# A change to a kernel

A Trainium2 kernel in raw Bass. Each change is traced through the code before it is run; then its result is given, and at the end why.

## The inputs

The reference program's inputs, by name, type and shape:

~~~text
x: float32 [2, 512, 512]
ctx_1024: float32 [2, 1024, 256]
mask_BxS2_bf1: bool [2, 1024]
L0_attn_W_in: float32 [512, 512]
L0_attn_W_out: float32 [512, 512]
L0_attn_log_A: float32 [32, 16]
L0_attn_W_dt: float32 [32, 512]
L0_attn_b_dt: float32 [32]
L0_xattn_Wq: float32 [512, 2048]
L0_xattn_Wk: float32 [256, 1024]
L0_xattn_Wv: float32 [256, 1024]
L0_xattn_Wo: float32 [2048, 512]
L0_ffn_norm1_w: float32 [512]
L0_ffn_norm2_w: float32 [512]
L0_ffn_wq: float32 [512, 2048]
L0_ffn_wk: float32 [512, 512]
L0_ffn_wv: float32 [512, 512]
L0_ffn_wo: float32 [2048, 512]
L0_ffn_gate_w: float32 [512, 8]
L0_ffn_w1: float32 [8, 512, 1024]
L0_ffn_w3: float32 [8, 512, 1024]
L0_ffn_w2: float32 [8, 1024, 512]
~~~

## The kernel

This version passes the check below. Parts that the changes do not touch are left out, as marked.

~~~python
from contextlib import ExitStack
import concourse.bass as bass
import numpy as np
from concourse import mybir
F32 = mybir.dt.float32
F16 = mybir.dt.float16
U8 = mybir.dt.uint8
U32 = mybir.dt.uint32
I32 = mybir.dt.int32
ALU = mybir.AluOpType
ACT = mybir.ActivationFunctionType
AX_X = mybir.AxisListType.X
P = 128
B, S, D = 2, 512, 512
T = B * S
NT = T // P
TPB = S // P
DC = D // P
S2, DCTX = 1024, 256
HD = 128
EPS = 1e-5
# ... lines 22 to 27 left out
CTL = CAP // P
# ... lines 29 to 45 left out
def split_banks(nc, sem, jobs, bank, ident, name):
    tr_done, hi_done, lo_done = sem(name + "_tr_done"), sem(name + "_hi_done"), sem(name + "_lo_done")
    nb = len(bank)
    def pe_job(pe, n):
        wait, blocks, _, _ = jobs[n]
# ... lines 51 to 56 left out
    def act_job(act, n):
        _, _, hi, _ = jobs[n]
        act.wait_ge(tr_done, n + 1)
        nc.scalar.copy(hi[0], hi[1](bank[n % nb])).then_inc(hi_done, 1)
    def dve_job(dve, n):
        _, _, hi, lo = jobs[n]
        dve.wait_ge(hi_done, n + 1)
        nc.vector.tensor_tensor(lo[0], lo[1](bank[n % nb]), hi[0], ALU.subtract).then_inc(lo_done, 1)
    return pe_job, act_job, dve_job, lo_done
def phase_ssm(nc, X, XT, CT, XG, x, ctxt, mask, W_in, W_out, log_A, W_dt, b_dt, consts, rope_in):
    identF, causal, maskb, flag, ropeC, ropeS = consts
    with ExitStack() as st:
# ... lines 69 to 73 left out
        win = sb("win", [P, DC, D], F32)
        wout = sb("wout", [P, DC, D], F32)
        wdt = sb("wdt", [32, D], F32)
        winT = sb("winT", [P, 2, DC, D], F16)
        woutT = sb("woutT", [P, 2, DC, D], F16)
# ... lines 79 to 97 left out
        tables_in, w_in, c_in, small_in = sem("tables_in"), sem("w_in"), sem("c_in"), sem("small_in")
# ... lines 99 to 110 left out
        jobs = []
        for k in range(DC):
            jobs.append(((w_in, 16), [(win[:, m, k * P:(k + 1) * P], m * P, P, P) for m in range(DC)],
                         (winT[:, 0, k, :], whole), (winT[:, 1, k, :], whole)))
        for i in range(NT):
            as4 = lambda ap: ap[:, :].rearrange("p (k t) -> p k t", k=DC)
            jobs.append(((x_in[i // TPB], 16), [(X[:, i, k * P:(k + 1) * P], k * P, P, P) for k in range(DC)],
                         (XT[:, 0, :, i * P:(i + 1) * P], as4), (XT[:, 1, :, i * P:(i + 1) * P], as4)))
        as_dt = lambda ap: ap[:, 0:DC * 32].rearrange("p (k h) -> p k h", k=DC)
        jobs.append(((w_in, 32), [(wdt[:, k * P:(k + 1) * P], k * 32, 32, P) for k in range(DC)],
                     (wdtT[:, 0, :, :], as_dt), (wdtT[:, 1, :, :], as_dt)))
        first_jobs = len(jobs)
        late = []
        for k in range(DC):
            late.append(((w_in, 48), [(wout[:, m, k * P:(k + 1) * P], m * P, P, P) for m in range(DC)],
# ... lines 126 to 132 left out
        tr_pe, tr_act, tr_dve, tr_lo = split_banks(nc, sem, jobs, bank[0:4], identF, "first")
# ... lines 134 to 136 left out
        def _(sp):
            sp.dma_start(win[:], W_in.rearrange("(m p) d -> p m d", p=P)).then_inc(w_in, 16)
            for b in range(B):
                sp.dma_start(X[:, b * TPB:(b + 1) * TPB, :], x[b].rearrange("(t p) d -> p t d", p=P)).then_inc(x_in[b], 16)
            sp.wait_ge(w_in, 16)
            sp.dma_start(wdt[:], W_dt).then_inc(w_in, 16)
            sp.wait_ge(w_in, 32)
            sp.dma_start(wout[:], W_out.rearrange("(m p) d -> p m d", p=P)).then_inc(w_in, 16)
# ... lines 145 to 157 left out
        def _(pool):
# ... lines 159 to 168 left out
            pool.wait_ge(tr_lo, first_jobs)
# ... lines 170 to 173 left out
        def _(pe):
            pe.wait_ge(ident_done, 1)
            for n in range(len(jobs)):
                tr_pe(pe, n)
            pe.wait_ge(tr_lo, first_jobs)
# ... lines 179 to 215 left out
        def _(act):
# ... lines 217 to 221 left out
            for n in range(len(jobs)):
                tr_act(act, n)
# ... lines 224 to 232 left out
            for n in range(2 * DC):
                m = n % DC
                act.wait_ge(z_ready, n + 1)
                act.wait_ge(zb_done, n + 1)
                if n >= 2:
                    act.wait_ge(dt_done, n - 1)
                nc.scalar.activation(za[:, n % 2, :], bank[n % 2][:, :], ACT.Abs, bias=bdt[:, m:m + 1]).then_inc(za_abs, 1)
                act.wait_ge(za_abs, n + 1)
                nc.scalar.activation(za[:, n % 2, :], za[:, n % 2, :], ACT.Exp, scale=-1.0).then_inc(za_exp, 1)
                act.wait_ge(za_exp, n + 1)
                nc.scalar.activation(za[:, n % 2, :], za[:, n % 2, :], ACT.Ln, bias=1.0).then_inc(za_ln, 1)
                act.wait_ge(dt_done, n + 1)
                act.wait_ge(negA_done, 1)
                if n >= 2:
                    act.wait_ge(scan_done, n - 1)
                nc.scalar.activation(dec[:, n % 2, :], dtb[:, n % 2, :], ACT.Exp, scale=negA[:, m:m + 1]).then_inc(dec_done, 1)
                act.wait_ge(scan_done, n + 1)
                nc.scalar.copy(YST[:, 0, m, (n // DC) * S:(n // DC + 1) * S], ys[:, n % 2, :]).then_inc(ys_hi, 1)
        @block.vector
        def _(dve):
            for n in range(len(jobs)):
                tr_dve(dve, n)
            for n in range(2 * DC):
                m, b = n % DC, n // DC
                dve.wait_ge(xp_hi, n + 1)
                dve.wait_ge(xp_f32, n + 1)
                nc.vector.tensor_tensor(XPT[:, 1, m, b * S:(b + 1) * S], xp[:, m, b * S:(b + 1) * S],
                                        XPT[:, 0, m, b * S:(b + 1) * S], ALU.subtract).then_inc(xp_lo, 1)
            for n in range(len(late)):
                late_dve(dve, n)
            dve.wait_ge(tables_in, 48)
            nc.vector.tensor_scalar(maskb[:].rearrange("p b s -> p (b s)"), mask_in[:], -1.0, -NEG, ALU.add,
                                    ALU.mult).then_inc(maskb_done, 1)
            for b in range(B):
                last = nc.vector.tensor_reduce(anyv[:, b:b + 1], mask_in[:, b * S2:(b + 1) * S2], AX_X, ALU.max)
            last.then_inc(any_done, 1)
            dve.wait_ge(any_done, 1)
            nc.vector.tensor_scalar(flag[:], anyv[:], PSCALE, None, ALU.mult).then_inc(flag_done, 1)
            dve.wait_ge(expA_done, 1)
            nc.vector.tensor_scalar(negA[:], logA[:], -1.0, None, ALU.mult).then_inc(negA_done, 1)
            for n in range(2 * DC):
                m, b = n % DC, n // DC
                dve.wait_ge(z_ready, n + 1)
                if n >= 1:
                    dve.wait_ge(scan_done, n)
                nc.vector.tensor_scalar(zb[:, n % 2, :], bank[n % 2][:, :], bdt[:, m:m + 1], 0.0, ALU.add,
                                        ALU.max).then_inc(zb_done, 1)
                dve.wait_ge(zb_done, n + 1)
                dve.wait_ge(za_ln, n + 1)
                if n >= 2:
                    dve.wait_ge(dec_done, n - 1)
                nc.vector.tensor_tensor(dtb[:, n % 2, :], zb[:, n % 2, :], za[:, n % 2, :], ALU.add).then_inc(dt_done, 1)
                dve.wait_ge(dec_done, n + 1)
                if n >= 2:
                    dve.wait_ge(ys_lo, n - 1)
                    dve.wait_ge(ys_hi, n - 1)
                nc.vector.tensor_tensor_scan(ys[:, n % 2, :], dec[:, n % 2, :], xp[:, m, b * S:(b + 1) * S], 0.0,
                                             ALU.mult, ALU.add).then_inc(scan_done, 1)
                dve.wait_ge(ys_hi, n + 1)
                nc.vector.tensor_tensor(YST[:, 1, m, b * S:(b + 1) * S], ys[:, n % 2, :],
                                        YST[:, 0, m, b * S:(b + 1) * S], ALU.subtract).then_inc(ys_lo, 1)
            for i in range(NT):
                dve.wait_ge(y_ready, i + 1)
                nc.vector.tensor_tensor(X[:, i, :], bank[2 + i % 2][:, :], X[:, i, :], ALU.add).then_inc(y_added, 1)
def phase_norm(nc, name, X, identF, XT=None, norm_w=None, layer=True, out=None, keep=None, add=None,
               rows=None, fetch=()):
    with ExitStack() as st:
        sem = phase_semaphores(nc, st)
        def sb(n, shape, dt):
            return st.enter_context(nc.sbuf_tensor(f"{name}_{n}", shape, dt))
        stats = sb("stats", [P, NT, 6], F32)
        mv = sb("mv", [P, NT, 2], F32)
        ve = sb("ve", [P, NT], F32)
        half = sb("half", [P, 1], F32)
        rstd = sb("rstd", [P, NT], F32)
        sq = sb("sq", [P, 2, D], F32)
        ms = sb("ms", [P, NT], F32)
        me = sb("me", [P, NT], F32)
        rr = sb("rr", [P, NT], F32)
        wb = sb("wb", [P, D], F32)
        XR = 4 if rows is None else NT
        xw = sb("xw", [P, 4, D], F32) if rows is None else rows
        bank = [st.enter_context(nc.psum_tensor(f"{name}_bank{i}", [P, 512], F32)) for i in range(4)]
# ... lines 316 to 323 stand in the diff
            for i in range(NT):
                src = xw[:, i % XR] if rms else X[:, i]
                as4 = lambda ap: ap[:, :].rearrange("p (k t) -> p k t", k=DC)
                jobs.append(((xw_done if rms else ln_done, i + 1),
                             [(src[:, k * P:(k + 1) * P], k * P, P, P) for k in range(DC)],
                             (XT[:, 0, :, i * P:(i + 1) * P], as4), (XT[:, 1, :, i * P:(i + 1) * P], as4)))
        tr_pe, tr_act, tr_dve, tr_lo = split_banks(nc, sem, jobs, bank, identF, name)
        block = st.enter_context(nc.Block())
        @block.sync
        def _(sp):
            for dst, src in fetch:
                sp.dma_start(dst, src).then_inc(fetched, 16)
            if rms:
                sp.dma_start(wb[:], norm_w.partition_broadcast(P)).then_inc(w_in, 16)
                sp.wait_ge(w_in, 16)
            if out is not None:
                for i in range(NT):
                    sp.wait_ge(ln_done, i + 1)
                    sp.dma_start(out[i // TPB, (i % TPB) * P:(i % TPB + 1) * P, :], X[:, i, :]).then_inc(out_done, 16)
                sp.wait_ge(out_done, 16 * NT)
            if fetch:
                sp.wait_ge(fetched, 16 * len(fetch))
        @block.gpsimd
        def _(pool):
            nc.gpsimd.memset(half[:], -0.5).then_inc(half_done, 1)
# ... lines 349 to 373 stand in the diff
                tr_pe(pe, n)
        @block.scalar
        def _(act):
            if rms:
                for i in range(NT):
                    if layer:
                        act.wait_ge(ln_done, i + 1)
# ... lines 381 to 417 stand in the diff
    NB = -(-NBLK // 4)
    KC = KVT.shape[2]
    WQ, WKV = DC * groups * HD, KC * HD
    causal = rope is not None
    JP, JO = 6, TPB
    JT = JP + JO
    NJ = 2 if causal else 1
    TAIL = 4
    if causal:
        proj = [("q", g) for g in range(groups)] + [("k", 0), ("v", 0)]
        slots = {0: ([("proj", 0)], []), 1: ([("proj", 1)], []), 2: ([("proj", 2)], []), 4: ([("proj", 3)], []),
                 5: ([("proj", 4)], []), 6: ([("proj", 5)], []), 8: ([("wo", 0)], []), 10: ([("wo", 1)], []),
                 12: ([("wo", 2)], []), 14: ([("wo", 3)], [])}
    else:
        proj = [("q", 0), ("q", 1), ("k", 0), ("k", 1), ("v", 0), ("v", 1)]
        slots = {0: ([("proj", 0)], []), 1: ([("proj", 1)], []), 2: ([("proj", 2)], []),
                 3: ([("proj", 3)], [("proj", 4)]), 4: ([("proj", 5)], []), 5: ([("wo", 0)], []),
                 6: ([("wo", 1)], []), 7: ([("wo", 2)], [("wo", 3)])}
    assert len(proj) == JP
    last_proj_slot = max(j for j, l in slots.items() if any(k == "proj" for k, _ in l[0] + l[1]))
    first_piece = last_proj_slot + 1
    def jobs_before(h):
        return JP if isinstance(h, int) and h == 0 else 2 * JP + JT * (h - 1)
    def projections_before(h):
        return jobs_before(h) if isinstance(h, int) and h <= 1 else jobs_before(h) - JO
    def slot_jobs(h, j, first, last, late=None):
        out, k = [], 0
        for jj in range(NS):
            for place, jobs in enumerate(slots.get(jj, ([], []))):
                for kind, i in jobs:
                    if kind == "wo" and first or kind == "proj" and last:
                        continue
                    if jj == j and late in (None, place):
                        out.append((kind, i, jobs_before(h) + k, k % NJ))
                    k += 1
        return out
    with ExitStack() as st:
        sem = phase_semaphores(nc, st)
        def sb(n, shape, dt):
            return st.enter_context(nc.sbuf_tensor(f"{name}_{n}", shape, dt))
        def pb(n, shape):
            return st.enter_context(nc.psum_tensor(f"{name}_{n}", shape, F32))
        WPraw = sb("WPraw", [P, WQ + 2 * WKV], F32)
        WP = sb("WP", [P, 2, WQ + 2 * WKV], F16)
        WOraw = sb("WOraw", [P, groups, D], F32)
        WO = sb("WO", [P, 2, groups, D], F16)
        QT = [sb(f"QT{b}", [P, 2, groups, S], F16) for b in range(B)]
        KT = [sb(f"KT{b}", [P, 2, keys], F16) for b in range(B)]
        V = [sb(f"V{b}", [P, 2, NBLK, HD], F16) for b in range(B)]
        OT = [sb(f"OT{b}", [P, 2, groups, S], F16) for b in range(B)]
        SC = [sb(f"SC{i}", [P, keys], F32) for i in range(2)]
        PN = [sb(f"PN{i}", [P, keys], F32) for i in range(2)]
        PT = [sb(f"PT{i}", [P, 2, NBLK, S], F16) for i in range(2)]
        mn = sb("mn", [P, 4], F32)
        sm = sb("sm", [P, 4], F32)
        rc = sb("rc", [P, 4], F32)
        rA = [sb(f"rA{i}", [P, S if causal else 1], F32) for i in range(2)]
        rB = [sb(f"rB{i}", [P, S if causal else 1], F32) for i in range(2)]
        psS = [pb(f"psS{i}", [P, NB * 512]) for i in range(2)]
        psT = [pb(f"psT{i}", [P, 512]) for i in range(2)]
        psO = pb("psO", [P, 512])
        psJ = [pb(f"psJ{i}", [P, 512]) for i in range(NJ)]
        s = lambda n: sem(f"{name}_{n}")
        wp_in, wp_hi, wp_done = s("wp_in"), s("wp_hi"), s("wp_done")
        wo_in, wo_hi, wo_done = s("wo_in"), s("wo_hi"), s("wo_done")
        scores_ready, masked, exp_done, recip_done, norm_done = (
            s("scores_ready"), s("masked"), s("exp_done"), s("recip_done"), s("norm_done"))
        tr_ready, tr_hi, tr_lo = s("tr_ready"), s("tr_hi"), s("tr_lo")
        pv_ready, o_hi, o_lo = s("pv_ready"), s("o_hi"), s("o_lo")
        job_ready, job_hi, job_free = s("job_ready"), s("job_hi"), s("job_free")
        rope_added, rope_hi, rope_done = s("rope_added"), s("rope_hi"), s("rope_done")
        pool_passed, dve_passed = s("pool_passed"), s("dve_passed")
        wp_pieces = [(WP[:, :, c:c + 512], WPraw[:, c:c + 512]) for c in range(0, WQ + 2 * WKV, 512)]
        wo_pieces = [(WO[:, :, g, :], WOraw[:, g, :]) for g in range(groups)]
        NWP, NWO = len(wp_pieces), len(wo_pieces)
        def step_pieces(kv, b, j, last_kv):
            i = j - first_piece
            if b == 0 and not last_kv and 0 <= i < NWP:
                return "wp", i, (kv + 1) * NWP + i
            if b == 1 and j < NWO:
# ... lines 498 to 530 left out
        def _(pool):
            def piece_low(what, i, n):
# ... lines 533 to 535 left out
                nc.gpsimd.tensor_tensor(dst[:, 1], src, dst[:, 0], ALU.subtract).then_inc(done, 1)
            def rope_sum(h, b, i, job):
                par = (b * (JP - 1) + i) % 2
                pool.wait_ge(job_free, job + 1)
                nc.gpsimd.tensor_tensor(rA[par][:], rA[par][:], rB[par][:], ALU.add).then_inc(rope_added, 1)
            def rope_low(h, b, i):
# ... lines 542 to 545 left out
                nc.gpsimd.tensor_tensor(dst[:, 1, :], rA[par][:], dst[:, 0, :], ALU.subtract).then_inc(rope_done, 1)
            def half(h, kv, b, first, last):
                for j in range(NS):
# ... lines 549 to 553 left out
                    nc.gpsimd.tensor_scalar(PN[j % 2][:, 0:w], SC[j % 2][:, 0:w], rc[:, j % 4:j % 4 + 1],
                                            PSCALE if flag is None else flag[:, b:b + 1], ALU.mult,
                                            ALU.mult).then_inc(norm_done, 1)
# ... lines 557 to 569 left out
            mid = halves(half)
            lo, hi = next(mid)
            with pool.Fori(lo, hi) as kv:
                for b in range(B):
                    half(kv * 2 + b, kv, b, False, False)
# ... lines 575 to 577 left out
        def _(pe):
# ... lines 579 to 618 left out
            def transposes(m, t, j):
                pe.wait_ge(norm_done, m + 1)
                for i in range(NB):
                    u = m * NB + i
                    wait_from(pe, tr_lo, u - 1)
# ... lines 624 to 627 left out
            def values(head, steps, b, g):
                pe.wait_ge(tr_lo, steps * NB)
# ... lines 630 to 636 left out
            def jobs(h, kv, b, j, first, last, late):
# ... lines 638 to 645 left out
            def half(h, kv, b, first, last):
                for j in range(NS + (TAIL if last else 0)):
# ... lines 648 to 654 left out
                    jobs(h, kv, b, j, first, last, 0)
# ... lines 656 to 658 left out
                    jobs(h, kv, b, j, first, last, 1)
# ... lines 660 to 666 left out
            mid = halves(half)
            lo, hi = next(mid)
            with pe.Fori(lo, hi) as kv:
                for b in range(B):
                    half(kv * 2 + b, kv, b, False, False)
# ... lines 672 to 689 left out
        def _(act):
# ... lines 691 to 703 left out
            def jobs(h, b, j, first, last, late):
# ... lines 705 to 707 left out
            def half(h, kv, b, first, last):
                for j in range(NS + (TAIL if last else 0)):
                    n = h * NS + j
                    if j in short:
                        jobs(h, b, j, first, last, 0)
                    if j < NS:
                        w = width(j % TPB)
                        act.wait_ge(masked, n + 1)
                        nc.scalar.activation(SC[j % 2][:, 0:w], SC[j % 2][:, 0:w], ACT.Exp,
                                             bias=mn[:, j % 4:j % 4 + 1], scale=-1.0,
                                             accum_out=sm[:, j % 4:j % 4 + 1]).then_inc(exp_done, 1)
                    if j not in short:
                        jobs(h, b, j, first, last, 0)
                    m = j - TAIL
                    if m % TPB == TPB - 1 and (m >= 0 or not first):
                        mb, mg = (b if m >= 0 else 1 - b), (m % NS) // TPB
                        act.wait_ge(pv_ready, h * groups + m // TPB + 1)
                        nc.scalar.activation(OT[mb][:, 0, mg, :], psO[:, :], ACT.Copy, scale=1.0 / PSCALE).then_inc(o_hi, 1)
                    jobs(h, b, j, first, last, 1)
# ... lines 727 to 759 left out
            mid = halves(half)
            lo, hi = next(mid)
            with act.Fori(lo, hi) as kv:
                for b in range(B):
                    half(kv * 2 + b, kv, b, False, False)
# ... lines 765 to 767 left out
        def _(dve):
            def job_low(h, b, i, job, bank):
                if plain(i):
                    dve.wait_ge(job_hi, plain_count(h, i))
                    dve.wait_ge(job_ready, job + 1)
                    nc.vector.tensor_tensor(job_view(i)(b, 1), psJ[bank][:, :], job_view(i)(b, 0),
                                            ALU.subtract).then_inc(job_free, 1)
# ... lines 775 to 780 left out
                nc.vector.tensor_tensor(rA[par][:], psJ[bank][:, :], ropeC[:], ALU.mult)
                nc.vector.tensor_tensor(rB[par][64:128, :], psJ[bank][0:64, :], ropeS[0:64, :], ALU.mult)
                nc.vector.tensor_tensor(rB[par][0:64, :], psJ[bank][64:128, :], ropeS[64:128, :],
                                        ALU.mult).then_inc(job_free, 1)
            def output_add(h, b, t, job, bank):
                dve.wait_ge(job_ready, job + 1)
                nc.vector.tensor_tensor(X[:, b * TPB + t, :], psJ[bank][:, :], X[:, b * TPB + t, :], ALU.add).then_inc(job_free, 1)
            def jobs(h, b, j, first, last, late):
# ... lines 789 to 793 left out
            def half(h, kv, b, first, last):
                for j in range(NS + (TAIL if last else 0)):
                    n = h * NS + j
                    if j < NS:
# ... lines 798 to 801 left out
                        nc.vector.tensor_tensor_reduce(out=SC[j % 2][:, 0:w], in0=psS[j % 2][:, 0:w],
                                                       in1=mask_of(b, j % TPB), scale=-SCORE_SCALE, scalar=3e38,
                                                       op0=ALU.add, op1=ALU.min,
                                                       accum_out=mn[:, j % 4:j % 4 + 1]).then_inc(masked, 1)
                    jobs(h, b, j, first, last, 0)
# ... lines 807 to 810 left out
                    if m % TPB == TPB - 1 and (m >= 0 or not first):
                        mb, mg = (b if m >= 0 else 1 - b), (m % NS) // TPB
                        dve.wait_ge(o_hi, h * groups + m // TPB + 1)
                        nc.vector.scalar_tensor_tensor(out=OT[mb][:, 1, mg, :], in0=psO[:, :], scalar=1.0 / PSCALE,
                                                       in1=OT[mb][:, 0, mg, :], op0=ALU.mult,
                                                       op1=ALU.subtract).then_inc(o_lo, 1)
                    jobs(h, b, j, first, last, 1)
                    m = j - 2
                    if m < NS and (m >= 0 or not first):
                        mj = m % NS
                        mt, mg = mj % TPB, mj // TPB
                        for i in range(NB):
# ... lines 823 to 826 left out
                            nc.vector.tensor_tensor(PT[mg % 2][:, 1, dst[0], dst[1]],
                                                    psT[(mj * NB + i) % 2][:, 0:len(bl) * P].rearrange("p (k t) -> p k t", t=P),
                                                    PT[mg % 2][:, 0, dst[0], dst[1]], ALU.subtract).then_inc(tr_lo, 1)
            for i, (dst, src) in enumerate(wp_pieces):
                dve.wait_ge(wp_hi, i + 1)
                nc.vector.tensor_tensor(dst[:, 1], src, dst[:, 0], ALU.subtract).then_inc(wp_done, 1)
            for i in range(JP):
                job_low(0, 0, i, i, i % NJ)
            mid = halves(half)
            lo, hi = next(mid)
            with dve.Fori(lo, hi) as kv:
                for b in range(B):
                    half(kv * 2 + b, kv, b, False, False)
# ... lines 840 to 847 left out
def phase_route(nc, XT, gate_w, W13, W13raw, wts, p12, slots, over):
    with ExitStack() as st:
# ... lines 850 to 866 left out
        before = sb("before", [P, NT + 1, E], F16)
# ... lines 868 to 922 left out
        def _(dve):
# ... lines 924 to 931 left out
            nc.vector.tensor_tensor(GWP[:, 1, :, :], GW[:], GWP[:, 0, :, :], ALU.subtract).then_inc(gw_done, 1)
# ... lines 933 to 940 left out
            nc.vector.tensor_tensor(dlt[:], top[:, :, 1], top[:, :, 0], ALU.subtract).then_inc(dlt_done, 1)
# ... lines 942 to 948 left out
            chained(nc.vector.tensor_tensor(picks[:], onehot[:, 0], onehot[:, 1], ALU.add))
            chained(nc.vector.memset(before[:, 0, :], 0.0))
            for i in range(NT):
                chained(nc.vector.tensor_tensor(before[:, i + 1, :], before[:, i, :], picks[:, i, :], ALU.add))
            nc.vector.tensor_copy(counts[:], expert[:, 0:1]).then_inc(picks_done, 1)
            dve.wait_ge(ex_done, 1)
            chained(nc.vector.tensor_scalar(ex1[:], ex[:], 1.0, None, ALU.add))
            chained(nc.vector.reciprocal(p12[:, 0, :], ex1[:]))
            chained(nc.vector.tensor_tensor(p12[:, 1, :], ex[:], p12[:, 0, :], ALU.mult))
            for k in range(2):
                last = nc.vector.tensor_tensor(part[:, k], onehot[:, k], p12[:, k, :].unsqueeze(2).broadcast_to(wide), ALU.mult)
            chained(last)
            chained(nc.vector.tensor_tensor(wts[:], part[:, 0], part[:, 1], ALU.add))
            dve.wait_ge(rank_ready, 1)
            chained(nc.vector.tensor_tensor(rank[:], psR[:, 0:NT * E].rearrange("p (t e) -> p t e", e=E),
                                            base[:].unsqueeze(1).broadcast_to(wide), ALU.add))
            for k in range(2):
                last = nc.vector.tensor_tensor(part[:, k], onehot[:, k], rank[:], ALU.mult)
            chained(last)
            chained(nc.vector.tensor_reduce(slotf[:], part[:], AX_X, ALU.add))
# ... lines 969 to 971 left out
            for i, (dst, src) in enumerate(pieces):
                dve.wait_ge(w13_hi, i + 1)
                nc.vector.tensor_tensor(dst[:, 1], src, dst[:, 0], ALU.subtract).then_inc(w13_done, 1)
def phase_moe_routed(nc, X, XT, XW, scratch, XG, YG, w1, w3, w2, W13raw, W13, W2raw, W2, p12, slots):
    with ExitStack() as st:
# ... lines 977 to 982 left out
        XR = scratch[:, 0:CTL, :]
# ... lines 984 to 993 left out
        Y1, Y2 = XW, XT[:].rearrange("p l k t -> p (l k t)").bitcast(F32).rearrange("p (t d) -> p t d", d=D)
# ... lines 995 to 998 left out
        tr_ready, tr_hi, tr_lo = sem("tr_ready"), sem("tr_hi"), sem("tr_lo")
# ... lines 1000 to 1016 left out
        def _(sp):
            def load_rows(e):
                wait_from(sp, tr_ready, DC * e)
                sp.dma_start(XR, xg_v[bass.ds(e, 1)].rearrange("o p r d -> p (o r) d")).then_inc(x_in, 16)
# ... lines 1021 to 1055 left out
        def _(pe):
            def transposes(e):
                pe.wait_ge(x_in, 16 * (e + 1))
                for k in range(DC):
                    wait_from(pe, tr_lo, DC * e + k - 1)
                    for r in range(CTL):
                        last = nc.tensor.transpose(psT[k % 2][:, r * P:(r + 1) * P], XR[:, r, k * P:(k + 1) * P], ident[:])
                    last.then_inc(tr_ready, 1)
            def step(e, first, last_e):
                if not first:
                    pe.wait_ge(w13_done, 8 * e)
                pe.wait_ge(tr_lo, DC * (e + 1))
# ... lines 1068 to 1119 left out
        def _(dve):
            def rows_low(e):
                for k in range(DC):
                    dve.wait_ge(tr_hi, DC * e + k + 1)
                    nc.vector.tensor_tensor(XGT[:, 1, k, :], psT[k % 2][:, 0:CAP], XGT[:, 0, k, :], ALU.subtract).then_inc(tr_lo, 1)
            def step(e, first, last):
                for f in range(FC):
# ... lines 1127 to 1129 left out
                    nc.vector.tensor_tensor(HF[f % 2][:], psU[f % 2][:, 0:CAP], SG[f % 2][:], ALU.mult).then_inc(h_done, 1)
                    dst, src = w2_pieces[f]
                    dve.wait_ge(w2_hi, n + 1)
                    nc.vector.tensor_tensor(dst[:, 1], src, dst[:, 0], ALU.subtract).then_inc(w2_done, 1)
                    dve.wait_ge(h_hi, n + 1)
                    nc.vector.tensor_tensor(HT[:, 1, f, :], HF[f % 2][:], HT[:, 0, f, :], ALU.subtract).then_inc(h_lo, 1)
                if not last:
                    rows_low(e + 1)
                for r in range(CTL):
                    if not last:
                        for i in range(3 * r, min(3 * r + 3, 8)):
                            dst, src = w13_pieces[i]
                            dve.wait_ge(w13_hi, 8 * e + i + 1)
                            nc.vector.tensor_tensor(dst[:, 1], src, dst[:, 0], ALU.subtract).then_inc(w13_done, 1)
# ... lines 1144 to 1148 left out
            for t in range(NT):
                dve.wait_ge(gathered[t], 32)
                nc.vector.scalar_tensor_tensor(out=X[:, t, :], in0=Y1[:, t, :], scalar=p12[:, 0, t:t + 1],
                                               in1=X[:, t, :], op0=ALU.mult, op1=ALU.add).then_inc(combined, 1)
                dve.wait_ge(combined, 2 * t + 1)
                nc.vector.scalar_tensor_tensor(out=X[:, t, :], in0=Y2[:, t, :], scalar=p12[:, 1, t:t + 1],
                                               in1=X[:, t, :], op0=ALU.mult, op1=ALU.add).then_inc(combined, 1)
def phase_moe_dense(nc, X, XT, wts, w1, w3, w2, W13raw, W13, W2raw, W2, scratch):
    with ExitStack() as st:
# ... lines 1158 to 1193 left out
        def _(pool):
            def split_w13(e, i):
# ... lines 1196 to 1199 left out
                nc.gpsimd.tensor_tensor(W13[:, 1, :, at[0], at[1]], W13raw[:, :, at[0], at[1]],
                                        W13[:, 0, :, at[0], at[1]], ALU.subtract).then_inc(w13_done, 1)
            def split_w2(e, i):
# ... lines 1203 to 1205 left out
                nc.gpsimd.tensor_tensor(W2[:, 1, i, :], W2raw[:, i, :], W2[:, 0, i, :], ALU.subtract).then_inc(w2_done, 1)
            def expert_steps(e, first, last):
                for q in range(UP):
# ... lines 1209 to 1219 left out
                    nc.gpsimd.tensor_tensor(HT[:, 1, f, b * S:(b + 1) * S], HF[q % 4][:], HT[:, 0, f, b * S:(b + 1) * S],
                                            ALU.subtract).then_inc(h_split, 1)
# ... lines 1222 to 1266 left out
        def _(dve):
            def expert_steps(e, first, last):
                for q in range(UP):
# ... lines 1270 to 1272 left out
                    nc.vector.tensor_tensor(HF[q % 4][:], psU[q % 2][:, :], SG[q % 2][:], ALU.mult).then_inc(h_done, 1)
                for t in range(NT):
                    dve.wait_ge(down_ready, e * NT + t + 1)
                    wait_from(dve, added, (e - 1) * NT + t + 1)
                    nc.vector.scalar_tensor_tensor(out=X[:, t, :], in0=psY[t % 2][:, :], scalar=wts[:, t, bass.ds(e, 1)],
                                                   in1=X[:, t, :], op0=ALU.mult, op1=ALU.add).then_inc(added, 1)
            over_experts(dve, expert_steps)
def decoder_layer(nc, x, ctxt, mask, W_in, W_out, log_A, W_dt, b_dt, xWq, xWk, xWv, xWo, norm1_w, norm2_w, wq, wk, wv, wo,
                  gate_w, w1, w3, w2, rope_in, XG, YG, out):
    with ExitStack() as st:
        def sb(name, shape, dt):
            return st.enter_context(nc.sbuf_tensor(name, shape, dt))
        X = sb("X", [P, NT, D], F32)
# ... lines 1286 to 1291 left out
        with ExitStack() as cross:
            CT = cross.enter_context(nc.sbuf_tensor("CT", [P, 2, DCTX // P, B * S2], F16))
            maskb = cross.enter_context(nc.sbuf_tensor("maskb", [P, B, S2], F32))
            phase_ssm(nc, X, XT, CT, XG, x, ctxt, mask, W_in, W_out, log_A, W_dt, b_dt,
                      (identF, causal, maskb, flag, ropeC, ropeS), rope_in)
            phase_norm(nc, "n1", X, identF, XT=XT)
            attention(nc, "xa", X, XT, CT, identF, xWq, xWk, xWv, xWo, 8, 2, S2,
                      lambda b, t: maskb[:, b, :], flag, None)
        rows = sb("rows", [P, 2, NT, D], F32)
        XW = rows[:, 0]
        X2 = rows[:, 1]
        phase_norm(nc, "n2", X, identF, XT=XT, norm_w=norm1_w, keep=X2)
        attention(nc, "sa", X, XT, XT, identF, wq, wk, wv, wo, 4, 4, S,
# ... lines 1305 to 1307 left out
        W2raw = sb("W2raw", [P, FC, D], F32)
        W2 = sb("W2", [P, 2, FC, D], F16)
# ... lines 1310 to 1313 left out
        phase_norm(nc, "n3", X, identF, XT=XT, norm_w=norm2_w, layer=False, add=X2, rows=XW,
# ... lines 1315 to 1319 left out
        with nc.If(overfull < 1):
            phase_moe_routed(nc, X, XT, XW, X2, XG, YG, w1, w3, w2, W13raw, W13, W2raw, W2, p12, slots)
        with nc.Else():
            phase_moe_dense(nc, X, XT, wts, w1, w3, w2, W13raw, W13, W2raw, W2, rows)
        phase_norm(nc, "n4", X, identF, out=out)
# ... lines 1325 to 1332 left out
def kernel(**inputs):
# ... lines 1334 to 1345 left out
    for name in ("expert_rows_dram", "expert_out_dram"):
        args.append(nc.dram_tensor(name, (E * CAP, D), F32).ap())
    args.append(nc.dram_tensor("out_0_dram", (B, S, D), F32, kind="ExternalOutput").ap())
# ... lines 1349 to 1351 left out
~~~

## The check

Each version is built for the chip and then run in the instruction-level simulator with its race detector on. The run must end, and the outputs must be finite and agree with the reference within bounds. A version can fail by a data race, a semaphore race, a deadlock, NaN or inf, wrong values, a read of memory that it has not written, or a refusal by the build. The simulator fills memory that was never written with NaN and refuses most reads of bytes that still belong to an earlier tile.

## Change 1, to the kernel above

~~~diff
--- before.py
+++ after.py
@@ -316,8 +316,8 @@
         s = lambda n: sem(f"{name}_{n}")
         half_done, w_in, stats_done, mv_done, ve_done, rstd_done, ln_done = (
             s("half_done"), s("w_in"), s("stats_done"), s("mv_done"), s("ve_done"), s("rstd_done"), s("ln_done"))
-        ms_done, me_done, rr_done, xr_done, xw_done, out_done = (
-            s("ms_done"), s("me_done"), s("rr_done"), s("xr_done"), s("xw_done"), s("out_done"))
+        ms_done, me_done, rr_done, xw_done, out_done = (
+            s("ms_done"), s("me_done"), s("rr_done"), s("xw_done"), s("out_done"))
         rms, fetched = norm_w is not None, s("fetched")
         jobs = []
         if XT is not None:
@@ -349,25 +349,24 @@
             pool.wait_ge(half_done, 1)
             if rms:
                 pool.wait_ge(w_in, 16)
-            for i in range(NT if layer else 0):
-                pool.wait_ge(mv_done, i + 1)
-                nc.gpsimd.tensor_scalar(ve[:, i:i + 1], mv[:, i, 1:2], EPS, 1.0, ALU.add, ALU.mult).then_inc(ve_done, 1)
-                pool.wait_ge(ve_done, i + 1)
-                nc.gpsimd.tensor_tensor(rstd[:, i:i + 1], ve[:, i:i + 1], half[:], ALU.pow).then_inc(rstd_done, 1)
-            for i in range(NT + 1 if rms else 0):
-                if i < NT:
-                    pool.wait_ge(ms_done, i + 1)
-                    nc.gpsimd.tensor_scalar(me[:, i:i + 1], ms[:, i:i + 1], 1.0 / D, EPS, ALU.mult, ALU.add).then_inc(me_done, 1)
-                    pool.wait_ge(me_done, i + 1)
-                    nc.gpsimd.tensor_tensor(rr[:, i:i + 1], me[:, i:i + 1], half[:], ALU.pow).then_inc(rr_done, 1)
-                if i >= 1:
-                    row = (i - 1) % XR
-                    pool.wait_ge(xr_done, i)
-                    if keep is not None:
-                        nc.gpsimd.tensor_copy(keep[:, i - 1, :], X[:, i - 1, :])
-                    if add is not None:
-                        nc.gpsimd.tensor_tensor(X[:, i - 1, :], X[:, i - 1, :], add[:, i - 1, :], ALU.add)
-                    nc.gpsimd.tensor_tensor(xw[:, row, :], xw[:, row, :], wb[:], ALU.mult).then_inc(xw_done, 1)
+            for i in range(NT + 4):
+                if layer and i < NT:
+                    pool.wait_ge(mv_done, i + 1)
+                    nc.gpsimd.tensor_scalar(ve[:, i:i + 1], mv[:, i, 1:2], EPS, 1.0, ALU.add, ALU.mult).then_inc(ve_done, 1)
+                    pool.wait_ge(ve_done, i + 1)
+                    nc.gpsimd.tensor_tensor(rstd[:, i:i + 1], ve[:, i:i + 1], half[:], ALU.pow).then_inc(rstd_done, 1)
+                n = i - 3
+                if rms and 0 <= n < NT:
+                    pool.wait_ge(ms_done, n + 1)
+                    nc.gpsimd.tensor_scalar(me[:, n:n + 1], ms[:, n:n + 1], 1.0 / D, EPS, ALU.mult, ALU.add).then_inc(me_done, 1)
+                    pool.wait_ge(me_done, n + 1)
+                    nc.gpsimd.tensor_tensor(rr[:, n:n + 1], me[:, n:n + 1], half[:], ALU.pow).then_inc(rr_done, 1)
+                n = i - 4
+                if 0 <= n < NT and keep is not None:
+                    nc.gpsimd.tensor_scalar(keep[:, n, :], X[:, n, :], 1.0, 1.0, ALU.mult, ALU.mult)
+                if 0 <= n < NT and add is not None:
+                    pool.wait_ge(xw_done, n + 1)
+                    nc.gpsimd.tensor_tensor(X[:, n, :], X[:, n, :], add[:, n, :], ALU.add)
         @block.tensor
         def _(pe):
             for n in range(len(jobs)):
@@ -381,37 +380,40 @@
                     if i >= 2:
                         act.wait_ge(ms_done, i - 1)
                     nc.scalar.activation(sq[:, i % 2, :], X[:, i, :], ACT.Square, accum_out=ms[:, i:i + 1]).then_inc(ms_done, 1)
-                    if i >= 1:
-                        row = i - 1
-                        act.wait_ge(rr_done, row + 1)
-                        if row >= 4:
-                            act.wait_ge(tr_lo, row - 3)
-                        nc.scalar.activation(xw[:, row % XR, :], X[:, row, :], ACT.Copy, scale=rr[:, row:row + 1]).then_inc(xr_done, 1)
-                    if i >= 2:
-                        tr_act(act, i - 2)
-                act.wait_ge(rr_done, NT)
-                act.wait_ge(tr_lo, NT - 4)
-                nc.scalar.activation(xw[:, (NT - 1) % XR, :], X[:, NT - 1, :], ACT.Copy,
-                                     scale=rr[:, NT - 1:NT]).then_inc(xr_done, 1)
-                tr_act(act, NT - 2)
-                tr_act(act, NT - 1)
+                    if i >= 3:
+                        tr_act(act, i - 3)
+                for i in range(NT - 3, NT):
+                    tr_act(act, i)
             else:
                 for i in range(len(jobs)):
                     tr_act(act, i)
         @block.vector
         def _(dve):
-            if layer:
-                for i in range(NT):
+            if rms:
+                dve.wait_ge(w_in, 16)
+            for i in range(NT + 5):
+                if layer and i < NT:
                     nc.vector.bn_stats(stats[:, i, :], X[:, i, :]).then_inc(stats_done, 1)
                     dve.wait_ge(stats_done, i + 1)
                     nc.vector.bn_aggr(mv[:, i, :], stats[:, i, :]).then_inc(mv_done, 1)
-                for i in range(NT):
-                    dve.wait_ge(rstd_done, i + 1)
-                    dve.wait_ge(mv_done, i + 1)
-                    nc.vector.tensor_scalar(X[:, i, :], X[:, i, :], mv[:, i, 0:1], rstd[:, i:i + 1], ALU.subtract,
+                n = i - 2
+                if layer and 0 <= n < NT:
+                    dve.wait_ge(rstd_done, n + 1)
+                    dve.wait_ge(mv_done, n + 1)
+                    nc.vector.tensor_scalar(X[:, n, :], X[:, n, :], mv[:, n, 0:1], rstd[:, n:n + 1], ALU.subtract,
                                             ALU.mult).then_inc(ln_done, 1)
-            for n in range(len(jobs)):
-                tr_dve(dve, n)
+                n = i - 3
+                if rms and 0 <= n < NT:
+                    dve.wait_ge(rr_done, n + 1)
+                    if layer:
+                        dve.wait_ge(ln_done, n + 1)
+                    if n >= XR:
+                        dve.wait_ge(tr_lo, n - XR + 1)
+                    nc.vector.scalar_tensor_tensor(out=xw[:, n % XR, :], in0=X[:, n, :], scalar=rr[:, n:n + 1], in1=wb[:],
+                                                   op0=ALU.mult, op1=ALU.mult).then_inc(xw_done, 1)
+                n = i - 5
+                if 0 <= n < len(jobs):
+                    tr_dve(dve, n)
 def attention(nc, name, X, XT, KVT, identF, Wq, Wk, Wv, Wo, kv_heads, groups, keys, mask_of, flag, rope):
     NS = groups * TPB
     NBLK = keys // P
~~~

### Trace

**Step 1, hunks in order.**
- Semaphores of `phase_norm`: `xr_done` is dropped.
- Pool: two loops become one of `NT + 4` = 12 trips. It does `ve`/`rstd` for row i, `me`/`rr` for row i-3, and the `keep` copy or the `add` for row i-4. The `wb` multiply leaves Pool; `keep` becomes a `tensor_scalar` by 1.0 twice; `add` now waits on `xw_done`.
- ACT: the `xw` writes and the `rr_done` and `xr_done` lines go; `tr_act` lags `Square` by 3.
- DVE: one loop of `NT + 5` = 13 trips does stats for row i, normalise for i-2, `xw` for i-3 by `scalar_tensor_tensor`, and `tr_dve` for i-5.

**Step 2, the calls.** NT = T // P = 8. Call n1 has layer and XT, no rms. Call n2 has layer, rms, `keep=X2`, and a local `xw` with XR = 4. Call n3 has `layer=False`, rms, `add=X2`, `rows=XW`, so XR = 8. Call n4 has layer and `out`, with no jobs. Some of n3's argument lines are left out.

**Step 3, does a wait on the removed semaphore remain?** `xr_done` was incremented by ACT's Copy and waited on by Pool; both lines are removed. `xw_done` is now incremented only by DVE; its waiters are PE, through the jobs tuple `(xw_done if rms else ln_done, i + 1)`, and Pool's add. A single in-order producer serves each threshold, so no wait can be met by a different increment.

**Step 4, normalise in place (n1, n2, n4).** Trip 0 issues `bn_stats` of row 0, waits `stats_done` 1 and issues `bn_aggr`. Trip 2 issues the stats of row 2, then waits `rstd_done` 1 and `mv_done` 1 before writing X[0]. `mv_done` 1 follows the wait on `stats_done` 1, so the stats read of X[0] is over. The pointer scalars `mv[:, 0, 0:1]` and `rstd[:, 0:1]` are both covered. In trip 9 row 7 waits for counts of 8. Pool's read of `mv[:, i, 1:2]` follows `mv_done`. On n4 the output DMA waits `ln_done` i+1, so it reads normalised rows.

**Step 5, the new `xw` instruction.** It reads X[n], `rr[:, n]` and `wb`, and writes slot n % XR.
- `wb` is loaded by DMA with `w_in` 16, and DVE waits for the full 16 before its loop.
- `rr` is written by Pool's `pow`, and `rr_done` n+1 is waited on.
- X[n] on n2 comes from the same engine. The Trainium skill's VectorE page warns that the engine's DRAIN does not make a read-after-write safe; `if layer: dve.wait_ge(ln_done, n + 1)` closes that.

Is slot reuse safe on n2? n = 4 in trip 7 writes slot 0 after `tr_lo` 1. `tr_dve(0)` ran in trip 5 after `hi_done` 1, ACT's copy waited `tr_done` 1, and PE's transposes of row 0 preceded that. n = 7 in trip 10 needs `tr_lo` 4, given by `tr_dve(3)` in trip 8. On n3, `n >= XR` is never true and each row has its own slot.

**Step 6, legality and arithmetic.** All SBUF operands are fp32 and start at partition 0, so the two-input quadrant hang does not arise. The tensor inputs are two and the scalar is a [P, 1] pointer. The value is (X * rr) * wb, the same product as ACT's scale followed by Pool's multiply. Pool's `keep` has immediate scalars of 1.0 and SBUF operands; the factors leave X unchanged.

**Step 7, does Pool's `keep` read X[n] before DVE has normalised it?** No wait stands at the copy itself. In trip i the copy takes n = i-4. In trip i-1 the same queue waited `ms_done` n+1, for that very row. ACT increments it by Square of row n, issued after `act.wait_ge(ln_done, i + 1)`. For n = 0, trip 3 waits `ms_done` 1, so `ln_done` 1 has been reached; for n = 7, trip 10 waits 8 and trip 11 copies. Nothing writes X[n] later in n2.

**Step 8, the add on n3.** Pool writes X[n] in trip n+4. The earlier readers are Square, covered by `ms_done` n+1 in trip n+3, and DVE's product, covered by `pool.wait_ge(xw_done, n + 1)`. PE reads `xw` under rms, not X. `layer` is false, so no stats read X. All three accesses are ordered.

**Step 9, can the lags form a cycle on n2?** In DVE trip i, the normalise of i-2 needs Pool's `rstd` from trip i-2. Before reaching it Pool finished trip i-3, whose `ms_done` wait is for row i-6; that row was normalised in DVE trip i-4.

The `xw` of i-3 in trip i needs `rr` from Pool trip i. That first needs `mv_done` i+1, issued at the top of the same DVE trip, and Square of i-3, whose row was normalised in trip i-1.

`tr_dve(i-5)` needs `tr_act(i-5)`, which stands on ACT after Square of i-2, whose row was normalised earlier in this same DVE trip. First case: i = 5, Square 3 then `tr_act(0)`. Middle: i = 8, the normalise of row 6 precedes `tr_dve(3)`, and Square 6 precedes `tr_act(3)`. Last: i = 10, 11, 12 take jobs 5, 6, 7, which ACT serves after its loop. `n = i - 5` reaches 7, so all eight jobs are served.

**Step 10, the same question on n3 and n1.** On n3, Pool trip i waits `xw_done` i-3, issued by DVE trip i-1, which needed `rr` from Pool trip i-1. `tr_dve(i-6)` in that DVE trip comes after the `xw` and needs no later Pool work. On n1, ACT only runs `tr_act` in order and PE waits `ln_done`. Job 0's low half comes in trip 5 after row 3, and what job i-5 needs of the normalising is `ln_done` i-4, issued in an earlier trip. PE's bank waits stand in the left-out lines of `split_banks`; with four banks, job n reusing the bank of n-4 is served by DVE four trips earlier, so the longer lag does not stall it.

**Step 11, PSUM and `sq`.** ACT reads a bank after `tr_done`, DVE after `hi_done`, so within one job no two engines share it at once through the printed waits; PE's reuse of a bank rests on its bank waits in the left-out lines. `sq[:, i % 2]` is rewritten after `ms_done` i-1, which covers row i-2. XT's high half is read by DVE after `hi_done`. These orders do not depend on the new interleaving.

**Step 12, weighing.** No race, cycle, unwritten read or illegal operand was found. The riskiest new access is Pool's unguarded `keep` read of X[n] on n2; `pool.wait_ge(ms_done, n + 1)` one trip earlier closes it, through ACT's wait on `ln_done`. What remains open lies in left-out lines of `split_banks` and of the n3 call. The forecast is a pass.

Verdict before the run: it passes the check (chance of passing: 92 in 100).

### Result

The version passed the check.

## Why change 1 passed

A near version deadlocked:

~~~text
DeadlockException: Deadlock detected!
simulate(): machine quiescent with 49 timeline(s) still parked — deadlock:
  core 0 I-5215: parked on SemWait { wait: SyncWait { sync_type: semaphore, id: 103, ant_name: Some("n2_mv_done"), wait_mode: sem_ge_imm, wait_value: Some(5), wait_reg: None }, receive_overhead_ns: 35 }
  core 0 I-5273: parked on SemWait { wait: SyncWait { sync_type: semaphore, id: 110, ant_name: Some("n2_xw_done"), wait_mode: sem_ge_imm, wait_value: Some(1), wait_reg: None }, receive_overhead_ns: 29 }
[cut]
~~~

From that version to this one:

~~~diff
--- before.py
+++ after.py
@@ -350,21 +350,22 @@
             if rms:
                 pool.wait_ge(w_in, 16)
-            for i in range(NT if layer else 0):
-                pool.wait_ge(mv_done, i + 1)
-                nc.gpsimd.tensor_scalar(ve[:, i:i + 1], mv[:, i, 1:2], EPS, 1.0, ALU.add, ALU.mult).then_inc(ve_done, 1)
-                pool.wait_ge(ve_done, i + 1)
-                nc.gpsimd.tensor_tensor(rstd[:, i:i + 1], ve[:, i:i + 1], half[:], ALU.pow).then_inc(rstd_done, 1)
-            for i in range(NT + 1 if rms else 0):
-                if i < NT:
-                    pool.wait_ge(ms_done, i + 1)
-                    nc.gpsimd.tensor_scalar(me[:, i:i + 1], ms[:, i:i + 1], 1.0 / D, EPS, ALU.mult, ALU.add).then_inc(me_done, 1)
-                    pool.wait_ge(me_done, i + 1)
-                    nc.gpsimd.tensor_tensor(rr[:, i:i + 1], me[:, i:i + 1], half[:], ALU.pow).then_inc(rr_done, 1)
-                if i >= 1:
-                    if keep is not None:
-                        nc.gpsimd.tensor_scalar(keep[:, i - 1, :], X[:, i - 1, :], 1.0, 1.0, ALU.mult, ALU.mult)
-                    if add is not None:
-                        pool.wait_ge(xw_done, i)
-                        nc.gpsimd.tensor_tensor(X[:, i - 1, :], X[:, i - 1, :], add[:, i - 1, :], ALU.add)
+            for i in range(NT + 4):
+                if layer and i < NT:
+                    pool.wait_ge(mv_done, i + 1)
+                    nc.gpsimd.tensor_scalar(ve[:, i:i + 1], mv[:, i, 1:2], EPS, 1.0, ALU.add, ALU.mult).then_inc(ve_done, 1)
+                    pool.wait_ge(ve_done, i + 1)
+                    nc.gpsimd.tensor_tensor(rstd[:, i:i + 1], ve[:, i:i + 1], half[:], ALU.pow).then_inc(rstd_done, 1)
+                n = i - 3
+                if rms and 0 <= n < NT:
+                    pool.wait_ge(ms_done, n + 1)
+                    nc.gpsimd.tensor_scalar(me[:, n:n + 1], ms[:, n:n + 1], 1.0 / D, EPS, ALU.mult, ALU.add).then_inc(me_done, 1)
+                    pool.wait_ge(me_done, n + 1)
+                    nc.gpsimd.tensor_tensor(rr[:, n:n + 1], me[:, n:n + 1], half[:], ALU.pow).then_inc(rr_done, 1)
+                n = i - 4
+                if 0 <= n < NT and keep is not None:
+                    nc.gpsimd.tensor_scalar(keep[:, n, :], X[:, n, :], 1.0, 1.0, ALU.mult, ALU.mult)
+                if 0 <= n < NT and add is not None:
+                    pool.wait_ge(xw_done, n + 1)
+                    nc.gpsimd.tensor_tensor(X[:, n, :], X[:, n, :], add[:, n, :], ALU.add)
         @block.tensor
         def _(pe):
~~~

DVE's new loop mixes stats, normalise and the `xw` product, so on n2 it waits for `rr_done` while later rows still lack stats. It holds because Pool interleaves likewise: in trip 3 it waits `mv_done` 4, which DVE's trip 3 has issued before its own `rr_done` wait, and then does `rr` for row 0 under `n = i - 3`.

The near version kept Pool's two separate loops: all eight `ve`/`rstd` rows before any `rr`. DVE in trip 3 had issued four `mv_done` increments and waited for `rr_done` 1, while Pool's fifth trip waited for `mv_done` 5. The message's `n2_mv_done` wait for 5 matches Pool, and `n2_xw_done` for 1 is likely PE's first transpose job. DVE's own wait is not among the lines printed, so its place in the cycle is read from the code.

The deciding rule comes from the code: on each in-order queue, whatever a wait needs must not stand behind an instruction that needs the waiter's later work. In the original kernel both engines finished the layer rows first: DVE issued every stats row without an `rr_done` wait, which protected Pool's split loops. n1 has no rms and n3 has `layer=False`, so neither can form this cycle.

On a chip. No chip run of this version is shown, and a pass in the simulator leaves that open.

The trace in hindsight. The forecast was right. Step 9 decided it: it noted that `rr` in Pool trip i first needs `mv_done` i+1, issued at the top of the same DVE trip. That is the link the near version broke, where Pool needed `mv_done` 5 against four issued. Step 7 closes the unguarded `keep` read, and step 8 the add. Step 10's claim that the longer lag does not stall PE rested on bank waits in the left-out lines of `split_banks`, and step 2 leaves part of the n3 call unseen. The pass settles those two doubts for this simulator run only.

To carry over. When one engine's separate loops are merged with lags, run its partner engine's queue trip by trip: a partner that still finishes one loop before the next can block the value the merged loop now needs early.
